# A change to a kernel

A Trainium2 kernel in raw Bass. Each change is traced through the code before it is run; then its result is given, and at the end why.

## The inputs

The reference program's inputs, by name, type and shape:

~~~text
L0_attn_x: float32 [8, 1024, 128]
L0_attn_ln_w: float32 [128]
L0_attn_ln_b: float32 [128]
L0_attn_in_proj_w: float32 [128, 800]
L0_attn_conv_w: float32 [512, 4]
L0_attn_conv_b: float32 [512]
L0_attn_dt_bias: float32 [32]
L0_attn_A_log: float32 [32]
L0_attn_D_skip: float32 [32]
L0_attn_rms_w: float32 [256]
L0_attn_out_proj_w: float32 [256, 128]
L0_attn_mlp_w1: float32 [128, 512]
L0_attn_mlp_b1: float32 [512]
L0_attn_mlp_w2: float32 [512, 128]
L0_attn_mlp_b2: float32 [128]
L0_ffn_Wr: float32 [128, 8]
L0_ffn_br: float32 [8]
L0_ffn_W1: float32 [8, 128, 512]
L0_ffn_b1: float32 [8, 512]
L0_ffn_W2: float32 [8, 512, 128]
L0_ffn_b2: float32 [8, 128]
~~~

## The kernel

This version passes the check below. Parts that the changes do not touch are left out, as marked.

~~~python
from contextlib import ExitStack
import concourse.bass as bass
from concourse import mybir
F32 = mybir.dt.float32
BF16 = mybir.dt.bfloat16
I32 = mybir.dt.int32
U32 = mybir.dt.uint32
ALU = mybir.AluOpType
ACT = mybir.ActivationFunctionType
AX = mybir.AxisListType
P = 128
SEQS, LEN, D = 8, 1024, 128
# ... lines 13 to 15 left out
HEADS, HD, INNER, STATE = 32, 8, 256, 128
TAPS = 4
HALO = TAPS - 1
XBLK = HALO + P
CONV = INNER + 2 * STATE
# ... lines 21 to 35 left out
def need(eng, sem, t, back=0):
    value = t + 1 - back
    if not isinstance(value, int) or value > 0:
        eng.wait_ge(sem, value)
carrier = [None]
def need_apart(eng, sem, t, back=0):
    need(eng, sem, t, back)
# ... lines 43 to 60 left out
def build(nc, x, ln_w, ln_b, in_proj_w, conv_w, conv_b, dt_bias, A_log, D_skip, rms_w, out_proj_w,
# ... lines 62 to 65 left out
    with ExitStack() as ctx:
        ctx.enter_context(nc.allow_non_contiguous_dma(reason="columns of a few hundred biases, one element a partition"))
        def sb(name, shape, dt=F32):
            return ctx.enter_context(nc.sbuf_tensor(name, shape, dt))
        stage_sems = []
        carrier[0] = nc.alloc_semaphore(name="carrier")
        def sem(name):
            s = nc.alloc_semaphore(name=name)
            stage_sems.append(s)
            return s
# ... lines 76 to 85 left out
        zrow = sb("zrow", [P, 8 * D])
        filled = nc.alloc_semaphore(name="filled")
        spilled = nc.alloc_semaphore(name="spilled")
        lnw = sb("lnw", [P, 1])
        lnb = sb("lnb", [P, 1])
        b1_col = sb("b1_col", [P, NF])
        brow = sb("brow", [P, EXPERTS])
        b2row = sb("b2row", [P, D])
        dskip = sb("dskip", [P, HEADS])
        w_in = sb("w_in", [P, CONV])
        tap_w = sb("tap_w", [P, 4, TAPS])
        tap_b = sb("tap_b", [P, 4])
        w_z = sb("w_z", [P, INNER])
        w_dt = sb("w_dt", [P, HEADS])
        w_out = sb("w_out", [P, 2, D])
        w_m1 = sb("w_m1", [P, FF])
        w_m2 = sb("w_m2", [P, NF, D])
        w_r = sb("w_r", [P, EXPERTS])
        mean = sb("mean", [P, TILES])
        rstd = sb("rstd", [P, TILES])
        ssq = sb("ssq", [P, TILES])
        token_of, choice_of = (sb(n, [P, COLS], U32) for n in ("token_of", "choice_of"))
        is_other, is_first = (sb(n, [P, COLS]) for n in ("is_other", "is_first"))
        logits = sb("logits", [P, TILES, EXPERTS])
        arena = sb("arena", [P, 72 * XBLK])
        xT = arena[:, :].rearrange("p (t c) -> p t c", c=XBLK)
        x1 = arena[:, 0:TILES * D].rearrange("p (t d) -> p t d", d=D)
        arena2 = sb("arena2", [P, TILES * ROWLEN])
        dec = arena2[:, 0:4 * TILES * HEADS].rearrange("p (f t h) -> p f t h", f=4, h=HEADS)
        pre, post, gapA, gapB = (dec[:, f] for f in range(4))
        rows = arena2[:, :].rearrange("p (t c) -> p t c", c=ROWLEN)
        arena3 = sb("arena3", [P, TILES * D])
        proj = arena3[:, :].rearrange("p (t d) -> p t d", d=D)
# ... lines 119 to 124 stand in the diff
        minus_m, mr = sb("minus_m", [P, TILES]), sb("mean_rstd", [P, TILES])
        with ExitStack() as st:
            st.callback(stage_over)
            def sbt(name, shape, dt=F32):
                return st.enter_context(nc.sbuf_tensor(name, shape, dt))
            def pst(name, shape):
                return st.enter_context(nc.psum_tensor(name, shape, F32))
            ONACT = 2
# ... lines 133 to 139 stand in the diff
            hc = sbt("n_hc", [P, SEQS - ONACT, D])
            stats = sbt("n_stats", [P, TILES, 6])
            sd2, scale2, sd1, shift2 = (sbt("n_" + n, [P, TILES]) for n in ("sd2", "scale2", "sd1", "shift2"))
# ... lines 143 to 148 left out
            alog, expa, aneg = (sbt("n_" + n, [P, HEADS]) for n in ("alog", "expa", "aneg"))
            pT = [pst(f"n_pT{k}", [P, 2, 512]) for k in range(2)]
            pR, pX = pst("n_pR", [P, 512]), pst("n_pX", [P, 512])
            pE = [pst(f"n_pE{k}", [P, 512]) for k in range(2)]
            pC = [pE[0][:, :], pE[1][:, :], pT[0][:, 0, :], pT[0][:, 1, :]]
            pG = [[pT[1][:, 0, :], pT[1][:, 1, :], pR[:, :], pX[:, :]], pC]
            s_x = [sem(f"n_x{g}") for g in range(STEPS)]
            (loaded, s_first, s_zrow, s_mask, s_ident, s_ones, s_masks, s_eps, s_stat, s_agg, s_root, s_sc, s_sh, s_hna, s_hc, s_hnp,
             s_turn, s_aff, s_halo, s_raw, s_raws, s_back, s_rawr, s_min, s_exp, s_ln, s_a, s_neg, s_dt, s_da, s_pc, s_post, s_pre,
             s_pg, s_gap, s_fin, s_all, s_fold) = (
                 sem("n_" + n) for n in (
# ... lines 160 to 166 stand in the diff
            def flat(f, q):
                return f[:, QT * q:QT * (q + 1), :].rearrange("p t h -> p (t h)")
            def flat_all(f):
                return f.rearrange("p t h -> p (t h)")
            @block.sync
# ... lines 172 to 182 stand in the diff
                         (brow[:, :], br.partition_broadcast(P)),
                         (b2row[:, :], mlp_b2.partition_broadcast(P)),
                         (w_m1[:, :], mlp_w1),
                         (w_m2[:, :, :], mlp_w2.rearrange("(c p) d -> p c d", p=P)),
                         (w_r[:, :], Wr)]
                assert len(loads) == LOADS
                for dst, src in loads:
                    sp.dma_start(dst, src).then_inc(loaded, 16)
                zeros = choice.rearrange("(n p r) d -> n p (r d)", p=P, r=8)
                sp.wait_ge(s_zrow, 1)
                for n in range(2 * TOKENS // (8 * P)):
                    sp.dma_start(zeros[n], zrow[:, :]).then_inc(filled, 16)
                sp.wait_ge(loaded, 16 * LOADS)
                need(sp, s_dt, QUARTERS - 1)
                sp.dma_start(decays[0], flat_all(dt)).then_inc(spilled, 16)
                need(sp, s_da, QUARTERS - 1)
                sp.dma_start(decays[1], flat_all(da)).then_inc(spilled, 16)
            @block.gpsimd
            def _(g_):
# ... lines 202 to 209 left out
                g_.memset(xT[:, 0:SEQS, 0:HALO], 0.0).then_inc(s_halo, 1)
# ... lines 211 to 229 left out
                def apply(g):
                    t = slice(SEQS * g + ONACT, SEQS * (g + 1))
                    wide = [P, SEQS - ONACT, D]
# ... lines 233 to 238 left out
                    g_.tensor_tensor(hn[:, g % 2, ONACT:SEQS, :], hc[:, :, :], scale2[:, t].unsqueeze(2).broadcast_to(wide),
                                     ALU.mult).then_inc(s_hnp, 1)
                def halo(g):
                    need(g_, s_aff, g)
                    g_.tensor_copy(xT[:, group(g + 1), 0:HALO], xT[:, group(g), P:XBLK]).then_inc(s_halo, 1)
# ... lines 244 to 254 left out
            def _(pe):
                def idle(count):
                    for _ in range(count):
                        pe.matmul(pE[1][:, :], ones[:, :], zrow[:, 0:512], start=True, stop=True)
                def turn(g):
                    need(pe, s_hna, g)
                    need(pe, s_hnp, g)
                    need(pe, s_aff, g, 2)
# ... lines 263 to 268 stand in the diff
                    for c in range(4):
                        t = QT * q + 4 * c
                        i = pe.matmul(pR[HEADS * c:HEADS * (c + 1), :], w_dt[:, :], xT[:, t:t + 4, HALO:XBLK], start=True, stop=True)
                    i.then_inc(s_raw, 1)
                def back(q):
                    need(pe, s_raws, q)
                    need(pe, s_rawr, q, 1)
                    by_tile = pX[:, :].rearrange("p (c j h) -> p j c h", c=4, h=HEADS)
                    for j in range(4):
                        i = pe.transpose(by_tile[:, j], raws[:, q % 2, P * j:P * (j + 1)], ident[:, :])
# ... lines 279 to 284 stand in the diff
                def gaps(h):
                    c0, c1, c2 = 2 * QC * h, 2 * QC * h + QC, 2 * QC * h + 2 * QC
                    da_all = flat_all(da)
# ... lines 288 to 294 left out
                    rows_of(3, c1 - QC // 2, c2 - QC // 2, 3, 0, True).then_inc(s_pg, 1)
                    pe.wait_ge(s_pg, 2 * h + 1)
# ... lines 297 to 303 left out
                    i.then_inc(s_pg, 1)
                pe.wait_ge(s_ones, 1)
                pe.wait_ge(s_zrow, 1)
                idle(WARM)
                pe.wait_ge(s_first, 16 * FIRST)
# ... lines 309 to 314 stand in the diff
                        back(g // 2 - 1)
                raw(QUARTERS - 1)
                back(QUARTERS - 1)
# ... lines 318 to 327 left out
            def _(a):
                first = [(lnw[:, :], ln_w.rearrange("(p a) -> p a", a=1)),
                         (lnb[:, :], ln_b.rearrange("(p a) -> p a", a=1)),
                         (w_dt[:, :], in_proj_w[:, INNER + CONV:INNER + CONV + HEADS]),
                         (dtb[:, :], dt_bias.partition_broadcast(P)),
                         (alog[:, :], A_log.partition_broadcast(P))]
                assert len(first) == FIRST
                for dst, src in first:
                    a.dma_start(dst, src).then_inc(s_first, 16)
                a.wait_ge(s_eps, 2)
                a.activation(warm[:, :], eps[:, :], ACT.Sqrt, bias=eps2[:, 0:1])
                def root(g):
                    need(a, s_agg, g)
                    a.activation(sd2[:, group(g)], mv[:, group(g), 1], ACT.Sqrt, bias=eps2[:, 0:1], scale=1.0 + EPS).then_inc(s_root, 1)
                def apply(g):
                    need(a, s_sh, g)
                    need(a, s_turn, g, 2)
                    for b in range(ONACT):
                        t = SEQS * g + b
                        i = a.activation(hn[:, g % 2, b, :], xall[:, t, :], ACT.Identity, bias=shift2[:, t:t + 1], scale=scale2[:, t:t + 1])
                    i.then_inc(s_hna, 1)
                def affine(g):
                    need(a, s_turn, g)
                    for h in range(2):
                        t = SEQS * g + 4 * h
# ... lines 353 to 358 stand in the diff
                    a.activation(raws[:, q % 2, :], pR[:, :], ACT.Copy).then_inc(s_raws, 1)
                def exp(q):
                    need(a, s_min, q)
                    a.activation(flat(work, q), flat(work, q), ACT.Exp).then_inc(s_exp, 1)
                def ln(q):
                    need(a, s_exp, q)
                    a.activation(flat(work, q), flat(work, q), ACT.Ln, bias=1.0).then_inc(s_ln, 1)
                def powers(q):
                    need(a, s_pc, q)
                    a.activation(flat(pre, q), pC[q], ACT.Exp, scale=-1.0).then_inc(s_pre, 1)
# ... lines 369 to 374 stand in the diff
                        a.wait_ge(s_first, 16 * FIRST)
                    if g >= 2:
                        affine(g - 2)
# ... lines 378 to 382 left out
                a.activation(sd1[:, :], mv[:, :, 1], ACT.Sqrt, bias=eps[:, 0:1]).then_inc(s_root, 1)
# ... lines 384 to 394 left out
                for h in range(2):
                    a.wait_ge(s_pg, 2 * h + 2)
                    for dst, q, bank in ((gapA, 2 * h, 0), (gapB, 2 * h, 1), (gapB, 2 * h + 1, 2), (gapA, 2 * h + 1, 3)):
                        a.activation(flat(dst, q), pG[h][bank], ACT.Exp).then_inc(s_gap, 1)
            @block.vector
            def _(v):
                def statistics(g):
                    v.wait_ge(s_x[g], 16)
                    for b in range(SEQS):
                        i = v.bn_stats(stats[:, SEQS * g + b, :], xall[:, SEQS * g + b, :])
                    i.then_inc(s_stat, 1)
                def moments(g):
                    need(v, s_stat, g)
                    for b in range(SEQS):
                        i = v.bn_aggr(mv[:, SEQS * g + b, :], stats[:, SEQS * g + b, :])
# ... lines 410 to 421 left out
                                    dtb[:, :].unsqueeze(1).broadcast_to([P, QT, HEADS]), ALU.add).then_inc(s_rawr, 1)
                def lesser(q):
# ... lines 424 to 429 stand in the diff
                                           op0=ALU.max, op1=ALU.add).then_inc(s_dt, 1)
                    need(v, s_dt, q)
# ... lines 432 to 436 left out
                for g in range(STEPS):
# ... lines 438 to 443 left out
                    if g == 6:
                        v.wait_ge(s_first, 16 * FIRST)
# ... lines 446 to 448 left out
                invert(STEPS - 1)
                shift(STEPS - 1)
# ... lines 451 to 456 stand in the diff
                v.tensor_scalar(aneg[:, :], expa[:, :], -1.0, None, ALU.mult).then_inc(s_neg, 1)
                biased(2)
                lesser(2)
# ... lines 460 to 465 stand in the diff
                for q in range(QUARTERS):
# ... lines 467 to 472 stand in the diff
            PAIRS = TILES // G2
            W = G2 * P
            WI = G2 * INNER
            BACK = SEQS // G2
            def sbt(name, shape, dt=F32):
# ... lines 478 to 484 stand in the diff
            bt = sbt("s_bt", [P, 2, W])
# ... lines 486 to 492 stand in the diff
            y2 = sbt("s_y2", [P, WI])
            zs = sbt("s_zs", [P, 2, WI])
            yg = sbt("s_yg", [P, 2, WI])
            sq = sbt("s_sq", [P, G2, INNER])
# ... lines 497 to 500 left out
            inverse = sbt("s_inverse", [P, 1])
            farthest = sbt("s_farthest", [P, 1])
# ... lines 503 to 511 stand in the diff
            s_far, s_ext, s_inv, s_all, s_row = (sem("s_" + n) for n in ("far", "ext", "inv", "all", "row"))
            s_xf, s_mr, s_mm = (sem("s_" + n) for n in ("xfirst", "mr", "mm"))
            block = st.enter_context(nc.Block())
# ... lines 515 to 523 left out
            def columns(m):
                return pU[m % 2][:, 0:G2 * XBLK].rearrange("p (t c) -> p t c", c=XBLK)
            def by_tile(ap):
                return ap.rearrange("p (t c) -> p t c", t=G2)
            def mine(p):
                q = G2 * (p % BACK)
                return state[:, q:q + G2, :].rearrange("p t c -> p (t c)")
            @block.sync
            def _(sp):
                sp.dma_start(x_first[:, :, :], x.rearrange("b (s p) d -> s p b d", p=P)[0]).then_inc(s_xf, 16)
            @block.gpsimd
            def _(g):
                def carry_a(p):
                    need(g, s_py, p, 3)
                    need(g, s_ua, p, 3)
                    need(g, s_st, p, BACK)
                    g.tensor_tensor(heads(sa[:, p % 3, :]), heads(mine(p)), spread(gapA, p), ALU.mult).then_inc(s_sa, 1)
                def scale(p):
                    need(g, s_xt, p)
                    need(g, s_py, p, 3)
                    g.tensor_tensor(heads(xa[:, p % 3, :]), heads(xt[:, p % 2, :]), spread(pre, p), ALU.mult).then_inc(s_xa, 1)
                def skip(p):
                    need(g, s_y2, p, 4)
                    g.tensor_tensor(dx[:, p % 4, :].rearrange("p (t h c) -> p t h c", t=G2, c=HD),
                                    xt[:, p % 2, :].rearrange("p (t h c) -> p t h c", t=G2, c=HD),
                                    dskip[:, :].unsqueeze(1).unsqueeze(3).broadcast_to([P, G2, HEADS, HD]), ALU.mult).then_inc(s_dx, 1)
                def gated(p):
                    need(g, s_y1, p)
                    need(g, s_dx, p)
                    need(g, s_yg, p, 1)
                    g.tensor_tensor(y2[:, :], y1[:, p % 2, :], dx[:, p % 4, :], ALU.add).then_inc(s_y2, 1)
                    need(g, s_y2, p)
                    need(g, s_zs, p)
                    need(g, s_sq, G2 * p + 1, 2 * G2)
                    need(g, s_pyt, p, 2)
                    g.tensor_tensor(yg[:, p % 2, :], y2[:, :], zs[:, p % 2, :], ALU.mult).then_inc(s_yg, 1)
# ... lines 560 to 589 stand in the diff
                def gram(p):
                    need(pe, s_bs, p)
                    need(pe, s_cs, p)
                    need(pe, s_zs, p, 2)
                    for t in range(G2):
                        r = slice(P * t, P * (t + 1))
                        i = pe.matmul(pG[:, r], bs[:, p % 2, r], cs[:, p % 3, r], start=True, stop=True)
                    i.then_inc(s_pg, 1)
                def project_z(p):
                    need(pe, s_gm, p + 1 if p + 1 < PAIRS else p)
                    for t in range(G2):
                        i = pe.matmul(pG[:, INNER * t:INNER * (t + 1)], xT[:, G2 * p + t, HALO:XBLK], w_z[:, :], start=True, stop=True)
                    i.then_inc(s_pz, 1)
                def states(p):
                    need(pe, s_bt, p)
                    need(pe, s_xa, p)
                    need(pe, s_st, p, 1)
                    for t in range(G2):
                        for c in range(2):
                            r = slice(CHUNK * c, CHUNK * (c + 1))
                            i = pe.matmul(pS[c][:, INNER * t:INNER * (t + 1)], bt[r, p % 2, P * t:P * (t + 1)],
                                          xa[r, p % 3, INNER * t:INNER * (t + 1)], start=True, stop=True)
                    i.then_inc(s_ps, 1)
                def outputs(p):
                    need(pe, s_gm, p)
                    need(pe, s_y1, p, 1)
                    for t in range(G2):
                        n = slice(INNER * t, INNER * (t + 1))
                        pe.matmul(pY[:, n], gm[:, p % 3, P * t:P * (t + 1)], xa[:, p % 3, n], start=(t == 0), stop=False,
                                  skip_group_check=True)
                    need(pe, s_sa, p)
                    need(pe, s_sb, p)
                    for t in range(G2):
                        n = slice(INNER * t, INNER * (t + 1))
                        for c, carried in enumerate((sa[:, p % 3, n], sB[:, p % 2, n])):
                            r = slice(CHUNK * c, CHUNK * (c + 1))
                            i = pe.matmul(pY[r, n], cs[:, p % 3, P * t + CHUNK * c:P * t + CHUNK * (c + 1)], carried, start=False, stop=True,
                                          skip_group_check=True)
                    i.then_inc(s_py, 1)
# ... lines 629 to 634 left out
                def out_project(p):
                    need(pe, s_yt, p)
                    for t in range(G2):
                        for c in range(2):
                            r = INNER * t + P * c
# ... lines 640 to 644 left out
                need(pe, s_bt, PAIRS - 1)
                pe.transpose(pTr[0:1, 0:P], farther[:, :], ident[:, :]).then_inc(s_row, 1)
            @block.scalar
# ... lines 648 to 653 stand in the diff
                            need(a, s_ptb, p, 2)
# ... lines 655 to 670 stand in the diff
                    need(a, s_ptx, p)
                    need(a, s_xa, p, 2)
                    need(a, s_dx, p, 2)
                    a.activation(xt[:, p % 2, :], pTr[:, 0:WI], ACT.Silu).then_inc(s_xt, 1)
                def silu_bt(p):
                    need(a, s_ptb, p)
                    need(a, s_ps, p, 2)
                    a.activation(bt[:, p % 2, :], pTr[:, 0:W], ACT.Silu).then_inc(s_bt, 1)
# ... lines 679 to 686 left out
                def squares(p):
                    for t in range(G2):
                        need(a, s_sq, G2 * p + t, G2)
                        a.activation(sq[:, t, :], yg[:, p % 2, INNER * t:INNER * (t + 1)], ACT.Square,
                                     accum_out=ssq[:, G2 * p + t:G2 * p + t + 1]).then_inc(s_sq, 1)
                def projected(p):
# ... lines 693 to 695 left out
                    a.activation(proj[:, G2 * p:G2 * (p + 1), :].rearrange("p t d -> p (t d)"), pO[:, 0:W], ACT.Copy).then_inc(s_o, 1)
                def residual_first(p):
# ... lines 698 to 703 left out
                    for i in range(2):
                        t = 2 * q + i
                        a.activation(res[:, q, i, :], x_first[:, t, :], ACT.Identity, bias=minus_m[:, t:t + 1], scale=rstd[:, t:t + 1])
                staged([(0, first_tap(0)), (0, first_tap(1)), (1, silu_b), (1, silu_c), (5, projected), (1, silu_x), (0, first_tap(2)),
                        (0, first_tap(3)), (1, silu_bt), (4, turned), (4, squares), (2, silu_z), (2, residual_first)])
            @block.vector
# ... lines 710 to 718 stand in the diff
                    return stage
                def mask(p):
                    need(v, s_pg, p)
                    need(v, s_py, p, 3)
                    v.tensor_tensor(by_tile(gm[:, p % 3, :]), by_tile(pG[:, 0:W]), causal[:, :].unsqueeze(1).broadcast_to([P, G2, P]),
                                    ALU.mult).then_inc(s_gm, 1)
                def add_a(p):
                    need(v, s_ps, p)
                    need(v, s_sa, p)
                    v.tensor_tensor(pS[0][:, 0:WI], sa[:, p % 3, :], pS[0][:, 0:WI], ALU.add).then_inc(s_ua, 1)
                def carry_b(p):
                    need(v, s_ua, p)
                    need(v, s_py, p, 2)
                    v.tensor_tensor(heads(sB[:, p % 2, :]), heads(pS[0][:, 0:WI]), spread(gapB, p), ALU.mult).then_inc(s_sb, 1)
                def add_b(p):
                    need(v, s_sb, p)
                    v.tensor_tensor(mine(p), sB[:, p % 2, :], pS[1][:, 0:WI], ALU.add).then_inc(s_st, 1)
                def scaled(p):
                    need(v, s_py, p)
                    need(v, s_y2, p, 2)
                    v.tensor_tensor(heads(y1[:, p % 2, :]), heads(pY[:, 0:WI]), spread(post, p), ALU.mult).then_inc(s_y1, 1)
                def extremes_of(p):
# ... lines 741 to 749 left out
                    if p == 15:
                        v.wait_ge(s_ext, 2)
                        v.reciprocal(inverse[:, :], extreme[:, 1:2]).then_inc(s_inv, 1)
# ... lines 753 to 760 stand in the diff
                v.wait_ge(s_all, 2)
                v.tensor_scalar(steep[0:1, :], farthest[0:1, :], STEEP, None, ALU.is_gt).then_inc(s_all, 1)
        is_steep = nc.values_load(steep[0:1, 0:1], min_val=0, max_val=1,
                                  skip_runtime_bounds_check_because="a comparison wrote it")
        with nc.If(is_steep > 0):
            with ExitStack() as st:
                st.callback(stage_over)
                def sbt(name, shape, dt=F32):
                    return st.enter_context(nc.sbuf_tensor(name, shape, dt))
                def pst(name, shape=[P, 512]):
                    return st.enter_context(nc.psum_tensor(name, shape, F32))
# ... lines 772 to 774 left out
                cv = sbt("g_cv", [P, 4, P])
                xs, bs, cs, bt, ud, ed, wt = (sbt("g_" + n, [P, P]) for n in ("xs", "bs", "cs", "bt", "ud", "ed", "wt"))
                gram_ = sbt("g_gram", [P, P])
                xt, zs, xd, xr, dx, y0, y1, y2, yg, sq, yt = (sbt("g_" + n, [P, INNER]) for n in (
                    "xt", "zs", "xd", "xr", "dx", "y0", "y1", "y2", "yg", "sq", "yt"))
                da_t, e_upto, e_after, e_all = (sbt("g_" + n, [P, HEADS]) for n in ("da", "eupto", "eafter", "eall"))
                state = sbt("g_state", [P, SEQS, INNER])
                decayed = sbt("g_decayed", [P, INNER])
                pU = [pst("g_pU0"), pst("g_pU1")]
                pTr, pG, pD, pY, pS, pO = (pst("g_" + n) for n in ("pTr", "pG", "pD", "pY", "pS", "pO"))
                (s_masks, s_const, s_done, s_u, s_tap, s_xs, s_b, s_c, s_z, s_pz, s_ptr, s_xt, s_bt, s_da, s_sums, s_exp, s_pg,
                 s_g, s_xd, s_xr, s_dx, s_ud, s_pd, s_ed, s_w, s_py, s_pi, s_ps, s_dec, s_ya, s_yb, s_yc, s_yg, s_pyt, s_yt,
                 s_po) = (sem("g_" + n) for n in (
                     "masks", "const", "done", "u", "tap", "xs", "b", "c", "z", "pz", "ptr", "xt", "bt", "da", "sums", "exp", "pg",
                     "g", "xd", "xr", "dx", "ud", "pd", "ed", "w", "py", "pi", "ps", "dec", "ya", "yb", "yc", "yg", "pyt", "yt",
                     "po"))
                s_dts = sem("g_dts")
                block = st.enter_context(nc.Block())
# ... lines 793 to 801 left out
                def _(sp):
                    sp.wait_ge(spilled, 32)
                    sp.dma_start(dts.rearrange("p t h -> p (t h)"), decays[0]).then_inc(s_dts, 16)
                    sp.dma_start(das.rearrange("p t h -> p (t h)"), decays[1]).then_inc(s_dts, 16)
# ... lines 806 to 815 left out
                def _(pe):
                    pe.wait_ge(s_masks, 4)
                    with pe.Fori(0, TILES) as t:
# ... lines 819 to 823 left out
                        i.then_inc(s_u, 1)
                        need(pe, s_xs, t)
                        pe.matmul(pG[:, P:P + INNER], xs[:, :], w_z[:, :], start=True, stop=True).then_inc(s_pz, 1)
                        pe.wait_ge(s_tap, 4 * t + 4)
# ... lines 828 to 839 left out
                        pe.matmul(pG[:, 0:P], bs[:, :], cs[:, :], start=True, stop=True).then_inc(s_pg, 1)
                        need_apart(pe, s_xd, t)
                        with pe.Fori(0, HEADS) as h:
# ... lines 843 to 846 left out
                            pe.matmul(pY[:, bass.ds(HD * h, HD)], wt[:, :], xd[:, bass.ds(HD * h, HD)],
                                      start=True, stop=True).then_inc(s_py, 1)
                        pe.matmul(pS[:, 0:INNER], cs[:, :], at_tile(state, t & (SEQS - 1)), start=True, stop=True).then_inc(s_pi, 1)
                        need(pe, s_xr, t)
                        need(pe, s_ya, t)
                        pe.matmul(pS[:, INNER:2 * INNER], bt[:, :], xr[:, :], start=True, stop=True).then_inc(s_ps, 1)
# ... lines 853 to 861 left out
                def _(a):
                    with a.Fori(0, TILES) as t:
                        need(a, s_u, t)
                        for m in range(4):
                            i = a.activation(cv[:, m, :], pU[m // 2][:, XBLK * (m % 2):XBLK * (m % 2) + P], ACT.Identity,
                                             bias=tap_b[:, m:m + 1], scale=tap_w[:, m, 0:1])
                        i.then_inc(s_tap, 1)
                        need(a, s_pz, t)
                        a.activation(zs[:, :], pG[:, P:P + INNER], ACT.Silu).then_inc(s_z, 1)
                        need(a, s_ptr, t)
                        a.activation(xt[:, :], pTr[:, 0:INNER], ACT.Silu).then_inc(s_xt, 1)
                        a.activation(bt[:, :], pTr[:, INNER:3 * P], ACT.Silu).then_inc(s_bt, 1)
                        a.activation(bs[:, :], cv[:, 2, :], ACT.Silu).then_inc(s_b, 1)
                        a.activation(cs[:, :], cv[:, 3, :], ACT.Silu).then_inc(s_c, 1)
# ... lines 876 to 889 left out
                def _(v):
                    v.memset(state[:, :, :], 0.0).then_inc(s_const, 1)
# ... lines 892 to 895 left out
                    with v.Fori(0, TILES) as t:
                        need(v, s_u, t)
                        v.tensor_copy(xs[:, :], xT[:, bass.ds(t, 1), HALO:XBLK].rearrange("p a c -> p (a c)")).then_inc(s_xs, 1)
                        v.tensor_copy(da_t[:, :], at_tile(das, t)).then_inc(s_da, 1)
                        for tap in range(1, TAPS):
                            v.wait_ge(s_tap, 4 * t + tap)
# ... lines 902 to 905 left out
                            i.then_inc(s_tap, 1)
                        need(v, s_xt, t)
                        v.tensor_tensor(heads(xd[:, :]), heads(xt[:, :]), over_channels(at_tile(dts, t)), ALU.mult).then_inc(s_xd, 1)
                        v.tensor_tensor(heads(dx[:, :]), heads(xt[:, :]), over_channels(dskip[:, :]), ALU.mult).then_inc(s_dx, 1)
# ... lines 910 to 920 left out
                        v.tensor_tensor(heads(y0[:, :]), heads(pS[:, 0:INNER]), over_channels(e_upto[:, :]), ALU.mult).then_inc(s_ya, 1)
                        need(v, s_ya, t)
                        v.tensor_tensor(y1[:, :], y0[:, :], pY[:, 0:INNER], ALU.add).then_inc(s_yb, 1)
                        need(v, s_yb, t)
                        v.tensor_tensor(y2[:, :], y1[:, :], dx[:, :], ALU.add).then_inc(s_yc, 1)
# ... lines 926 to 932 left out
                        v.tensor_tensor(mine, decayed[:, :], pS[:, INNER:2 * INNER], ALU.add).then_inc(s_done, 1)
        with ExitStack() as st:
# ... lines 935 to 937 left out
            def sbt(name, shape, dt=F32):
                return st.enter_context(nc.sbuf_tensor(name, shape, dt))
            def pst(name, shape=[P, 512]):
                return st.enter_context(nc.psum_tensor(name, shape, F32))
# ... lines 942 to 958 left out
            s_x = [sem(f"m_x{k}") for k in range(2)]
            (s_r, s_res, s_h0, s_h0b, s_pT, s_hT, s_ph, s_h1a, s_h1b, s_pm, s_at, s_un, s_x1, s_xl, s_keep, s_px, s_xlT, s_pl,
             s_lg, s_hn) = (sem("m_" + n) for n in (
                 "r", "res", "h0", "h0b", "pT", "hT", "ph", "h1a", "h1b", "pm", "at", "un", "xone", "xl", "keep", "px",
                 "xlT", "pl", "lg", "hn"))
            s_ph2 = sem("m_ph2")
            s_extra2 = sem("m_extra2")
            s_st = [sem(f"m_st{i}") for i in range(3)]
            s_var = [sem(f"m_var{i}") for i in range(3)]
            s_sd = [sem(f"m_sd{i}") for i in range(3)]
            s_rs = [sem(f"m_rs{i}") for i in range(3)]
# ... lines 970 to 974 left out
            def _(sp):
                for k in range(2):
                    sp.dma_start(rows[:, bass.ds(SEQS * k, SEQS), 0:D], x_v[k]).then_inc(s_x[k], 16)
                with sp.Fori(1, STEPS // 2) as j:
                    for k in range(2):
                        sp.wait_ge(s_x[k], 16 * j)
# ... lines 981 to 998 left out
            def _(a):
                def root(n):
                    def stage(g, m):
# ... lines 1002 to 1004 left out
                        a.activation(sd[:, n, k], mv[:, n, k, :, 1], ACT.Sqrt, bias=eps[:, 0:1]).then_inc(s_sd[n], 1)
# ... lines 1006 to 1015 left out
                def turned(g, m):
                    need(a, s_pT, g)
                    need(a, s_ph, g, NB)
                    a.activation(hT[:, m % NB, :], pT[:, 0:N], ACT.Identity, bias=lnb[:, 0:1], scale=lnw[:, 0:1]).then_inc(s_hT, 1)
                def relus(g, m):
                    need(a, s_pm, g, NB)
                    for half_, (ready, done) in enumerate(((s_ph, s_h1a), (s_ph2, s_h1b))):
                        need(a, ready, g)
                        for c in range(2 * half_, 2 * half_ + 2):
                            ins = a.activation(h1[:, m % NB, c, :], pH[half_][:, N * (c % 2):N * (c % 2 + 1)], ACT.Relu,
                                               bias=b1_col[:, c:c + 1])
# ... lines 1027 to 1031 left out
                a.activation(sd_y[:, :], ssq[:, :], ACT.Sqrt, bias=eps[:, 0:1], scale=1.0 / INNER).then_inc(s_extra2, 1)
                skewed8(a, [(0, centre_x), (1, root(0)), (7, root(1)), (10, root(2)), (3, turned), (12, turned_xl), (4, relus)])
            @block.vector
            def _(v):
                def x1_of(g):
                    return lambda i: x1[:, bass.ds(G * g + i, 1), :].rearrange("p a d -> p (a d)")
                def statistics(n, of):
                    def stage(g, m):
# ... lines 1040 to 1043 left out
                        ins.then_inc(s_st[n], 1)
# ... lines 1045 to 1146 left out
        with ExitStack() as st:
            st.callback(stage_over)
            def sbt(name, shape, dt=F32):
                return st.enter_context(nc.sbuf_tensor(name, shape, dt))
            def pst(name, shape=[P, 512]):
                return st.enter_context(nc.psum_tensor(name, shape, F32))
# ... lines 1153 to 1168 left out
            s_hot, s_mm, s_rows = sem("r_hot"), sem("r_mm"), sem("r_rows")
            s_here, s_high, s_low, s_bits = (sem("r_" + n) for n in ("here", "high", "low", "bits"))
# ... lines 1171 to 1185 left out
            s_c, s_v, s_ex, s_exp, s_q, s_pg, s_tot, s_end, s_off, s_pos, s_pi, s_go = (
                sem("r_" + n) for n in ("c", "v", "ex", "exp", "q", "pg", "tot", "end", "off", "pos", "pi", "go"))
            s_digit, s_cand, s_later, s_found, s_cnt_v, s_cnt_a, s_hi, s_low_i, s_lo, s_fine = (
                sem("r_" + n) for n in ("digit", "cand", "later", "found", "cnt_v", "cnt_a", "hi", "low_i", "lo", "fine"))
            LOW = 7
            COARSE, FINE = 10, 4
# ... lines 1192 to 1251 left out
            def _(sp):
                rows_d = table.rearrange("(p s b) c -> s p b c", s=STEPS, p=P)
                sp.wait_ge(s_go, 2)
                for step in range(STEPS):
                    sp.dma_start(rows_d[step], rows[:, SEQS * step:SEQS * (step + 1), :]).then_inc(s_rows, 16)
                sp.wait_ge(s_rows, 16 * STEPS)
            @block.scalar
            def _(a):
# ... lines 1260 to 1262 left out
                a.activation(lo[:, :], lo_i[:, :], ACT.Copy, scale=2.0 ** -LOW).then_inc(s_lo, 1)
                def counted_above(i):
                    need(a, s_cand, i)
                    a.wait_ge(*((s_hi, 1) if i < COARSE else (s_fine, 1)))
                    src = hi if i < COARSE else fine
# ... lines 1268 to 1272 left out
                def low_digit(j, k):
# ... lines 1274 to 1276 left out
                    a.activation(digits[:, k, :, 1, :], here[:, k], ACT.Identity, scale=own[:, 0:1]).then_inc(s_low, 1)
                sets(a, low_digit)
            @block.tensor
            def _(pe):
                for q in range(4):
                    pe.wait_ge(s_q, q + 1)
                    pe.transpose(pG[:, P * q:P * (q + 1)], gq[:, q, :], ident[:, :]).then_inc(s_pg, 1)
# ... lines 1284 to 1307 left out
            def _(v):
# ... lines 1309 to 1340 left out
                v.wait_ge(s_pg, 4)
# ... lines 1342 to 1347 left out
                def counts(i):
                    need(v, s_cand, i)
                    src = hi if i < COARSE else fine
# ... lines 1351 to 1451 left out
        with ExitStack() as st:
# ... lines 1453 to 1464 left out
            def sbt(name, shape, dt=F32):
                return st.enter_context(nc.sbuf_tensor(name, shape, dt))
            def pst(name, shape=[P, 512]):
                return st.enter_context(nc.psum_tensor(name, shape, F32))
# ... lines 1469 to 1491 left out
            s_in = [sem(f"c_in{g}") for g in range(GROUPS)]
            (s_ys2, s_st, s_var, s_nm, s_sd, s_rs, s_sh, s_yna, s_ot, s_out) = (
                sem("c_" + n) for n in ("ys", "st", "var", "minus", "sd", "rs", "shift", "yna", "ot", "out"))
# ... lines 1495 to 1510 left out
            s_we = [sem("e_we0"), sem("e_we1")]
            s_xg = [sem(f"e_xg{k}") for k in range(RING)]
            s_scat = [sem(f"e_scat{k}") for k in range(RING)]
            (s_rows, s_turned, s_bias, s_g1, s_g2, s_gate, s_pt, s_xgT, s_ph, s_h, s_po, s_o, s_pb, s_yo) = (
                sem("e_" + n) for n in ("rows", "turned", "bias", "g1", "g2", "gate", "pt", "xgT", "ph", "h", "po", "o", "pb", "yo"))
# ... lines 1516 to 1529 left out
            def _(sp):
                sp.dma_start(brows[0:EXPERTS * NF, :], b1.rearrange("e (c p) -> (e c) p", p=P)).then_inc(s_rows, 16)
                sp.dma_start(brows[EXPERTS * NF:NR, :], b2).then_inc(s_rows, 16)
                for e in range(EXPERTS):
                    if e >= 2:
                        need(sp, s_po, STEP * (e - 1) - 1)
                    sp.dma_start(we1[:, e % 2, :], W1[e]).then_inc(s_we[e % 2], 16)
                    sp.dma_start(we2[:, e % 2], W2[e].rearrange("(c p) d -> p c d", p=P)).then_inc(s_we[e % 2], 16)
                for n in range(TOTAL - RING, TOTAL):
                    sp.wait_ge(s_scat[n % RING], 16 * blocks_upto(n))
                def load(g):
                    sp.dma_start(ys[:, of_group(g)], part(first_v, g)).then_inc(s_in[g], 16)
                    sp.dma_start(yb[:, of_group(g)], part(other_v, g)).then_inc(s_in[g], 16)
                def store(g):
                    need(sp, s_ot, g)
                    sp.dma_start(part(out_v, g), ys[:, of_group(g)]).then_inc(s_out, 16)
                in_turn(GROUPS, [(0, load), (8, store)])
                sp.wait_ge(s_out, 16 * GROUPS)
# ... lines 1548 to 1613 left out
            def _(a):
                def silus(n):
                    need(a, s_po, n, 2)
                    w = P * sizes[n]
                    for c in range(NF):
                        f = NF * expert(n) + c
                        need(a, s_ph, NF * n + c)
                        a.activation(hb[:, n % 2, c, 0:w], pH[c][:, 0:w], ACT.Silu, bias=bcols[:, f:f + 1]).then_inc(s_h, 1)
                def outs(n):
# ... lines 1623 to 1626 left out
                    a.activation(oT[:, n % 2, 0:w], pO[:, 0:w], ACT.Identity, bias=bcols[:, f:f + 1]).then_inc(s_o, 1)
# ... lines 1628 to 1631 left out
                def rooted(g):
                    need(a, s_var, g)
                    w = widths[g]
                    a.activation(c_sd[:, g, 0:w], c_mv[:, g, 0:w, 1], ACT.Sqrt, bias=eps[:, 0:1]).then_inc(s_sd, 1)
# ... lines 1636 to 1643 left out
            def _(v):
# ... lines 1645 to 1666 left out
                def moments(g):
# ... lines 1668 to 1671 left out
                    ins.then_inc(s_st, 1)
# ... lines 1673 to 1703 left out
~~~

## The check

Each version is built for the chip and then run in the instruction-level simulator with its race detector on. The run must end, and the outputs must be finite and agree with the reference within bounds. A version can fail by a data race, a semaphore race, a deadlock, NaN or inf, wrong values, a read of memory that it has not written, or a refusal by the build. The simulator fills memory that was never written with NaN and refuses most reads of bytes that still belong to an earlier tile.

## Change 1, to the kernel above

~~~diff
--- before.py
+++ after.py
@@ -119,6 +119,8 @@
         tmp = arena3[:, :].rearrange("p (f t h) -> p f t h", f=4, h=HEADS)
         dt, da, tail, work = (tmp[:, f] for f in range(4))
         mv = sb("moments", [P, TILES, 2])
+        cv = sb("s_cv", [P, 2, 4, 2 * P])
+        state = sb("s_state", [P, SEQS, INNER])
         FRONT = 4
         x_first = sb("x_first", [P, SEQS, D])
         res = sb("m_res", [P, FRONT, 2, D])
@@ -133,7 +135,7 @@
             QUARTERS = STEPS // 2
             QT = TILES // QUARTERS
             QC = QT * HEADS
-            LOADS, FIRST = 13, 5
+            LOADS, FIRST, CONVS = 10, 5, 3
             WARM = 9
             xall = sbt("n_x", [P, TILES, D])
             hn = sbt("n_hn", [P, 2, SEQS, D])
@@ -160,7 +162,12 @@
                      "loaded", "first", "zrow", "mask", "ident", "ones", "masks", "eps", "stat", "agg", "root", "sc", "sh", "hna", "hc",
                      "hnp", "turn", "aff", "halo", "raw", "raws", "back", "rawr", "min", "exp", "ln", "a", "neg", "dt", "da", "pc", "post",
                      "pre", "pg", "gap", "fin", "all", "fold"))
+            s_convs, s_pu, s_whole, s_shifted = (sem("n_" + n) for n in ("convs", "pu", "whole", "shifted"))
             x_v = x.rearrange("b (s p) d -> s p b d", p=P)
+            def first_pair(f):
+                return f.rearrange("p (t c) -> p t c", t=2)
+            def first_u(m):
+                return pE[m // 2][:, 2 * P * (m % 2):2 * P * (m % 2 + 1)]
             block = st.enter_context(nc.Block())
             def group(g):
                 return slice(SEQS * g, SEQS * (g + 1))
@@ -172,11 +179,12 @@
             def _(sp):
                 for g in range(STEPS):
                     sp.dma_start(xall[:, group(g), :], x_v[g]).then_inc(s_x[g], 16)
+                for dst, src in ((w_in[:, :], in_proj_w[:, INNER:INNER + CONV]),
+                                 (tap_w[:, :, :], conv_w.rearrange("(m p) k -> p m k", p=P)),
+                                 (tap_b[:, :], conv_b.rearrange("(m p) -> p m", p=P))):
+                    sp.dma_start(dst, src).then_inc(s_convs, 16)
                 loads = [(wo[:, :, :], out_proj_w.rearrange("(c p) d -> p c d", p=P)),
                          (rmsw[:, :], rms_w.rearrange("(c p) -> p c", p=P)),
-                         (w_in[:, :], in_proj_w[:, INNER:INNER + CONV]),
-                         (tap_w[:, :, :], conv_w.rearrange("(m p) k -> p m k", p=P)),
-                         (tap_b[:, :], conv_b.rearrange("(m p) -> p m", p=P)),
                          (dskip[:, :], D_skip.partition_broadcast(P)),
                          (w_z[:, :], in_proj_w[:, 0:INNER]),
                          (b1_col[:, :], mlp_b1.rearrange("(c p) -> p c", p=P)),
@@ -263,6 +271,10 @@
                     for b in range(SEQS):
                         i = pe.transpose(pT[g % 2][:, b // 4, P * (b % 4):P * (b % 4 + 1)], hn[:, g % 2, b, :], ident[:, :])
                     i.then_inc(s_turn, 1)
+                def project_first(m):
+                    pe.wait_ge(s_convs, 16 * CONVS)
+                    need(pe, s_aff, 0)
+                    pe.matmul(first_u(m), w_in[:, P * m:P * (m + 1)], xT[:, 0:2, HALO:XBLK], start=True, stop=True).then_inc(s_pu, 1)
                 def raw(q):
                     need(pe, s_aff, 2 * q + 1)
                     need(pe, s_raws, q, 1)
@@ -279,6 +291,8 @@
                     i.then_inc(s_back, 1)
                 def sums(q):
                     need(pe, s_da, q)
+                    if q < 2:
+                        pe.wait_ge(s_shifted, 6 * (q + 1))
                     if q >= 2:
                         need(pe, s_aff, STEPS - 1)
                     pe.matmul(pC[q], centre[:, :], flat(da, q), start=True, stop=True).then_inc(s_pc, 1)
@@ -309,6 +323,8 @@
                 pe.wait_ge(s_ident, 1)
                 for g in range(STEPS):
                     turn(g)
+                    if 3 <= g < 7:
+                        project_first(g - 3)
                     if g >= 2 and g % 2 == 0:
                         raw(g // 2 - 1)
                     if g >= 3 and g % 2:
@@ -353,6 +369,10 @@
                         i = a.activation(xT[:, t:t + 4, HALO:XBLK], pT[g % 2][:, h, :].rearrange("p (t c) -> p t c", c=P),
                                          ACT.Identity, bias=lnb[:, 0:1], scale=lnw[:, 0:1])
                     i.then_inc(s_aff, 1)
+                def whole_tap(m):
+                    need(a, s_pu, m)
+                    a.activation(first_pair(cv[:, 0, m, :]), first_pair(first_u(m)), ACT.Identity,
+                                 bias=tap_b[:, m:m + 1], scale=tap_w[:, m, TAPS - 1:TAPS]).then_inc(s_whole, 1)
                 def kept(q):
                     need(a, s_raw, q)
                     need(a, s_back, q, 2)
@@ -369,6 +389,10 @@
                     a.activation(flat(post, q), pC[q], ACT.Exp).then_inc(s_post, 1)
                 for g in range(STEPS):
                     root(g)
+                    if g == 4:
+                        a.wait_ge(s_convs, 16 * CONVS)
+                    if g >= 4:
+                        whole_tap(g - 4)
                     if g >= 1:
                         apply(g - 1)
                     if g == 2:
@@ -424,6 +448,18 @@
                     need(v, s_rawr, q)
                     v.scalar_tensor_tensor(out=flat(work, q), in0=flat(dt, q), scalar=-1.0, in1=flat(dt, q),
                                            op0=ALU.mult, op1=ALU.min).then_inc(s_min, 1)
+                def shifted_taps(m0):
+                    need(v, s_whole, m0 + 1)
+                    k = 3 * m0
+                    for tap in range(TAPS - 2, -1, -1):
+                        by = TAPS - 1 - tap
+                        for m in (m0, m0 + 1):
+                            if by > 1:
+                                v.wait_ge(s_shifted, k - 1)
+                            to = first_pair(cv[:, 0, m, :])[:, :, by:P]
+                            v.scalar_tensor_tensor(out=to, in0=first_pair(first_u(m))[:, :, 0:P - by], scalar=tap_w[:, m, tap:tap + 1], in1=to,
+                                                   op0=ALU.mult, op1=ALU.add).then_inc(s_shifted, 1)
+                            k += 1
                 def decay(q):
                     need(v, s_ln, q)
                     v.scalar_tensor_tensor(out=flat(dt, q), in0=flat(dt, q), scalar=0.0, in1=flat(work, q),
@@ -451,6 +487,8 @@
                 biased(1)
                 lesser(1)
                 v.tensor_copy(mean[:, :], mv[:, :, 0]).then_inc(s_all, 1)
+                v.wait_ge(s_convs, 16 * CONVS)
+                shifted_taps(0)
                 need(v, s_root, STEPS)
                 v.reciprocal(rstd[:, :], sd1[:, :]).then_inc(s_all, 1)
                 v.wait_ge(s_a, 1)
@@ -460,6 +498,7 @@
                 v.wait_ge(loaded, 16 * LOADS)
                 for c in range(2):
                     v.tensor_scalar(w_out[:, c, :], wo[:, c, :], rmsw[:, c:c + 1], None, ALU.mult).then_inc(s_fold, 1)
+                shifted_taps(2)
                 v.wait_ge(s_neg, 1)
                 biased(3)
                 lesser(3)
@@ -467,6 +506,7 @@
                     decay(q)
                 for q in range(QUARTERS):
                     weighted(q)
+                v.memset(state[:, :, :], 0.0)
         with ExitStack() as st:
             st.callback(stage_over)
             G2 = 2
@@ -478,7 +518,6 @@
                 return st.enter_context(nc.sbuf_tensor(name, shape, dt))
             def pst(name, shape=[P, 512]):
                 return st.enter_context(nc.psum_tensor(name, shape, F32))
-            cv = sbt("s_cv", [P, 2, 4, W])
             bs = sbt("s_bs", [P, 2, W])
             cs = sbt("s_cs", [P, 3, W])
             xt = sbt("s_xt", [P, 2, WI])
@@ -486,7 +525,6 @@
             xa = sbt("s_xa", [P, 3, WI])
             dx = sbt("s_dx", [P, 4, WI])
             gm = sbt("s_gm", [P, 3, W])
-            state = sbt("s_state", [P, SEQS, INNER])
             sa = sbt("s_sa", [P, 3, WI])
             sB = sbt("s_sb", [P, 2, WI])
             y1 = sbt("s_y1", [P, 2, WI])
@@ -503,9 +541,9 @@
             pU = [pst("s_pU0"), pst("s_pU1")]
             pS = [pst("s_pSa"), pst("s_pSb")]
             pTr, pG, pY, pO = (pst("s_" + n) for n in ("pTr", "pG", "pY", "pO"))
-            (s_z0, s_ptx, s_ptb, s_xt, s_bt, s_bs, s_cs, s_pg, s_gm, s_xa, s_dx, s_ps, s_sa, s_ua, s_sb, s_st, s_py, s_y1,
+            (s_ptx, s_ptb, s_xt, s_bt, s_bs, s_cs, s_pg, s_gm, s_xa, s_dx, s_ps, s_sa, s_ua, s_sb, s_st, s_py, s_y1,
              s_y2, s_pz, s_zs, s_yg, s_sq, s_pyt, s_yt, s_po, s_o) = (sem("s_" + n) for n in (
-                 "zero", "ptx", "ptb", "xt", "bt", "bs", "cs", "pg", "gm", "xa", "dx", "ps", "sa", "ua", "sb", "st", "py", "y1",
+                 "ptx", "ptb", "xt", "bt", "bs", "cs", "pg", "gm", "xa", "dx", "ps", "sa", "ua", "sb", "st", "py", "y1",
                  "y2", "pz", "zs", "yg", "sq", "pyt", "yt", "po", "o"))
             s_u, s_tap0, s_tap1, s_tap2, s_tap3 = ([sem(f"s_{n}{m}") for m in range(4)] for n in ("u", "ta", "tb", "tc", "td"))
             s_tap = [s_tap0, s_tap1, s_tap2, s_tap3]
@@ -560,30 +598,31 @@
                 g.tensor_tensor(mr[:, :], mean[:, :], rstd[:, :], ALU.mult).then_inc(s_mr, 1)
                 g.wait_ge(s_mr, 1)
                 g.tensor_scalar(minus_m[:, :], mr[:, :], -1.0, None, ALU.mult).then_inc(s_mm, 1)
-                g.wait_ge(s_z0, 1)
                 staged([(1, carry_a), (1, scale), (3, gated), (1, skip)])
             @block.tensor
             def _(pe):
                 def project(m):
                     def stage(p):
+                        if p == 0:
+                            return
                         if m < 2:
-                            need(pe, s_tap[3][m + 2], p, 1)
+                            need(pe, s_tap[3][m + 2], p, 2)
                         else:
-                            need(pe, s_tap[3][m - 2], p)
+                            need(pe, s_tap[3][m - 2], p, 1)
                         pe.matmul(pU[m % 2][:, 0:G2 * XBLK], w_in[:, P * m:P * (m + 1)],
                                   xT[:, G2 * p:G2 * (p + 1), :].rearrange("p t c -> p (t c)"), start=True, stop=True).then_inc(s_u[m], 1)
                     return stage
                 def turn_x(p):
                     need(pe, s_bt, p, 1)
-                    need(pe, s_tap[3][0], p)
-                    need(pe, s_tap[3][1], p)
+                    need(pe, s_tap[3][0], p, 1)
+                    need(pe, s_tap[3][1], p, 1)
                     for t in range(G2):
                         for m in range(2):
                             i = pe.transpose(pTr[:, INNER * t + P * m:INNER * t + P * (m + 1)], cv[:, p % 2, m, P * t:P * (t + 1)], ident[:, :])
                     i.then_inc(s_ptx, 1)
                 def turn_b(p):
                     need(pe, s_xt, p)
-                    need(pe, s_tap[3][2], p)
+                    need(pe, s_tap[3][2], p, 1)
                     for t in range(G2):
                         i = pe.transpose(pTr[:, P * t:P * (t + 1)], cv[:, p % 2, 2, P * t:P * (t + 1)], ident[:, :])
                     i.then_inc(s_ptb, 1)
@@ -648,6 +687,8 @@
             def _(a):
                 def first_tap(m):
                     def stage(p):
+                        if p == 0:
+                            return
                         if m < 2:
                             need(a, s_ptx, p, 2)
                         elif m == 2:
@@ -655,16 +696,16 @@
                             need(a, s_bs, p, 2)
                         else:
                             need(a, s_cs, p, 2)
-                        need(a, s_u[m], p)
+                        need(a, s_u[m], p, 1)
                         a.activation(by_tile(cv[:, p % 2, m, :]), columns(m)[:, :, 0:P], ACT.Identity,
                                      bias=tap_b[:, m:m + 1], scale=tap_w[:, m, 0:1]).then_inc(s_tap[0][m], 1)
                     return stage
                 def silu_b(p):
-                    need(a, s_tap[3][2], p)
+                    need(a, s_tap[3][2], p, 1)
                     need(a, s_pg, p, 2)
                     a.activation(bs[:, p % 2, :], cv[:, p % 2, 2, :], ACT.Silu).then_inc(s_bs, 1)
                 def silu_c(p):
-                    need(a, s_tap[3][3], p)
+                    need(a, s_tap[3][3], p, 1)
                     need(a, s_py, p, 3)
                     a.activation(cs[:, p % 3, :], cv[:, p % 2, 3, :], ACT.Silu).then_inc(s_cs, 1)
                 def silu_x(p):
@@ -710,9 +751,11 @@
             def _(v):
                 def taps(m0):
                     def stage(p):
+                        if p == 0:
+                            return
                         for tap in range(1, TAPS):
                             for m in (m0, m0 + 1):
-                                need(v, s_tap[tap - 1][m], p)
+                                need(v, s_tap[tap - 1][m], p, 1)
                                 v.scalar_tensor_tensor(out=by_tile(cv[:, p % 2, m, :]), in0=columns(m)[:, :, tap:tap + P],
                                                        scalar=tap_w[:, m, tap:tap + 1], in1=by_tile(cv[:, p % 2, m, :]),
                                                        op0=ALU.mult, op1=ALU.add).then_inc(s_tap[tap][m], 1)
@@ -753,8 +796,6 @@
                     if p == 16:
                         v.wait_ge(s_inv, 1)
                         v.tensor_tensor(farther[:, :], inverse[:, :], extreme[:, 0:1], ALU.max).then_inc(s_all, 1)
-                v.memset(state[:, :, :], 0.0).then_inc(s_z0, 1)
-                v.wait_ge(s_z0, 1)
                 staged([(0, extremes_of), (0, taps(0)), (1, mask), (3, scaled), (0, taps(2)), (2, add_a), (2, carry_b), (2, add_b)])
                 v.wait_ge(s_row, 1)
                 v.tensor_reduce(farthest[0:1, :], pTr[0:1, 0:P], AX.X, ALU.max).then_inc(s_all, 1)
~~~

### Trace

**Step 1. Hunks in order.**
- `cv` (2·4·256·4 = 8192 B a partition) and `state` (8·256·4 = 8192 B) move from the second stage to the outer scope.
- `LOADS` goes from 13 to 10, and `CONVS = 3` is new.
- New semaphores `s_convs, s_pu, s_whole, s_shifted`; new views `first_pair` and `first_u` (halves of banks `pE[0]`, `pE[1]`).
- Sync: `w_in`, `tap_w`, `tap_b` load on `s_convs`.
- Tensor: `project_first(m)` is new; `sums(q)` for q < 2 waits on `s_shifted`; the loop calls `project_first(g - 3)` for g = 3..6.
- Scalar: `whole_tap(m)` is new, called at g >= 4 before `apply(g - 1)`.
- Vector: `shifted_taps(0)`, `shifted_taps(2)` and a memset of `state` at the stage's end.
- Second stage: `s_z0`, its waits and its memset go; pair 0 skips project, first_tap and taps, and counts on `s_u` and `s_tap` shift by one.

**Step 2. Loads.** Is `LOADS` still right? Three entries leave the old list of 13, so 10 remain: `wo`, `rmsw`, `dskip`, `w_z`, `b1_col`, `brow`, `b2row`, `w_m1`, `w_m2`, `w_r`. The assertion holds. The three moved transfers give `s_convs` 48 in all, and every reader waits for 16·3 = 48, the full count, so partial completions cannot satisfy the wait.

**Step 3. Arithmetic of the first pair.** Does the split convolution match? `whole_tap` writes bias + w[3]·u for all 128 columns of each tile. `shifted_taps` then adds w[2]·u shifted by 1, w[1] by 2 and w[0] by 3, over `by:P`. Tiles 0 and 1 belong to step 0, whose halo `xT[:, 0:SEQS, 0:HALO]` is memset to 0, so leaving the halo out changes nothing. The matmul's moving operand is 2·128 = 256 fp32 columns, which is half a 2 KiB bank. The arithmetic agrees.

**Step 4. `s_shifted` by hand.** For m0 = 0, k = 0 and 1 have by = 1 and wait only on `s_whole` >= 2. k = 2 waits for 1, k = 3 for 2, k = 4 for 3, k = 5 for 4. Each waits for the previous update of the same m. For m0 = 2, k starts at 6, and k = 8 waits for 7. `sums(0)` waits for 6 and `sums(1)` for 12, so those matmuls do not overwrite `pE[0]` or `pE[1]` early. These counts close.

**Step 5. The tensor queue.** When can `project_first(0)` issue? The loop is
`turn(g)` then `if 3 <= g < 7: project_first(g - 3)`.
At g = 3, `turn(3)` stands ahead of `project_first(0)`, and it starts with `need(pe, s_hna, 3)`. `need` waits for t + 1 - back, so the value is 4. The semaphore waits on the engine's stream stand in order: the Trainium skill's PSUM page says matmuls start and complete in program order, with only weight loads pulled ahead. Therefore `project_first(0)` cannot raise `s_pu` before `s_hna` reaches 4.

**Step 6. Who raises `s_hna`?** On scalar, `apply(g)` ends in `i.then_inc(s_hna, 1)`, once after its two activations. The loop calls `apply(g - 1)` if g >= 1:
- g = 1: apply(0), `s_hna` = 1.
- g = 2: apply(1), `s_hna` = 2.
- g = 3: apply(2), `s_hna` = 3.
- g = 4: apply(3), `s_hna` = 4.

So the fourth increment belongs to scalar trip g = 4.

**Step 7. What stands before apply(3) in trip 4?** The order is `root(4)`, `a.wait_ge(s_convs, 48)`, `whole_tap(0)`, then `apply(3)`. `whole_tap(0)` begins with `need(a, s_pu, 0)`, which waits for `s_pu` >= 1. The only printed increment of `s_pu` is at the end of `project_first`, and its first call is that of step 5. Scalar's queue is strict FIFO by the skill's PSUM page, so apply(3) cannot pass the blocked wait.

The chain is: `whole_tap(0)` needs `project_first(0)`; that follows `turn(3)`; `turn(3)` needs apply(3); apply(3) follows `whole_tap(0)`. It is a closed cycle over two engines.

**Step 8. Could another line break the cycle?** Is there an earlier `project_first`? No: the guard starts at g = 3. Does `turn(3)` come after it? No, the diff's context prints `turn(g)` first. Might `s_hna` hold more than 3 by then? Its increment appears in `apply` alone on scalar; the gpsimd half uses `s_hnp`. The left-out lines after the scalar loop are reached only once the loop has finished. `need` drops a wait only when the value is not positive; here the values are 4 and 1. Nothing printed breaks the cycle.

The trips before it run. At scalar g = 2 and 3, `affine(0)` and `affine(1)` need `s_turn` 1 and 2, given by `turn(0)` and `turn(1)`, which need only apply(0) and apply(1). Tensor reaches `turn(3)` and scalar reaches trip 4.

**Step 9. Bank sharing.** `project_first(1)` writes the other half of `pE[0]`, with no wait on `s_whole` for m = 0, so does it overlap the read by `whole_tap(0)`? Its `turn(4)` needs apply(4), which on scalar stands after `whole_tap(1)`, behind the same kind of cycle. Since `project_first(0)` is never issued, this access is not reached.

**Step 10. Second stage and legality.** With pair 0 skipped, `need(..., p, 1)` waits for p, which is the number of increments after pairs 1..p; at p = 0 it waits for nothing. `need(pe, s_tap[3][m + 2], p, 2)` waits for p - 1, the taps of pair p - 1. These agree. The new operands are fp32; scalar and vector read PSUM and write SBUF, both allowed. The total of SBUF cannot be formed from the printed lines.

**Step 11. Weighing.** The cycle of steps 5 to 8 is met on every schedule, early in the first stage, before any output is written and before any new bank sharing. The forecast is that scalar blocks at `whole_tap(0)` and tensor at `turn(3)`, and the run does not end.

Verdict before the run: it deadlocks (chance of passing: 2 in 100).

### Result

The version deadlocked.

~~~text
DeadlockException: Deadlock detected!
simulate(): machine quiescent with 15 timeline(s) still parked — deadlock:
  Core 0: ACT waits for PE, PE waits for ACT.
  The program has branches, so an instruction said to be still to come may never run.
  Core 0: ACT is stuck at I-436 (Activation, kernel.py:374): n_pu (Sem150) is 0 and must be >= 1. PE I-270 (Matmult, kernel.py:277) would add 1, but comes 10 instructions after I-259, where PE is stuck; 3 more 
~~~

## Trying a fix

Steps 5 to 8 found it: ACT stuck at I-436 with n_pu (Sem150) 0 is `whole_tap(0)`, while PE stands at I-259, before project_first's I-270. The message is cut after "3 more". The repair must put `whole_tap(g - 4)` behind `apply(g - 1)`.

~~~diff
--- before.py
+++ after.py
@@ -392,6 +392,4 @@
                     if g == 4:
                         a.wait_ge(s_convs, 16 * CONVS)
-                    if g >= 4:
-                        whole_tap(g - 4)
                     if g >= 1:
                         apply(g - 1)
@@ -400,4 +398,6 @@
                     if g >= 2:
                         affine(g - 2)
+                        if g >= 4:
+                            whole_tap(g - 4)
                     if g >= 4 and g % 2 == 0:
                         kept(g // 2 - 2)
~~~

In trip 4, `apply(3)` now precedes `whole_tap(0)`, so `turn(3)` and `project_first(0)` can run; trips 5 to 7 follow the same order. `project_first(1)` follows `turn(4)`, whose `apply(4)` stands after `whole_tap(0)`, so the shared bank stays ordered; likewise for m = 3. Left-out calls of `kept`, likely early enough for `back(0)` and `back(1)`, and any later `idle` writing `pE[1]` are the remaining risks. Chance of passing: 80 in 100.

The patched version passed the check.

The run confirms that the new order ends with right outputs; the patched version was not run on a chip. The patch cures the fault and keeps every part of the change; it gives up only `whole_tap`'s place ahead of `apply` and `affine`. "The repair must put" is too strong: calling `project_first(g - 3)` before `turn(g)` would open the cycle as well. The try calls the calls of `kept` left out, but the context of its own diff prints them: `kept(0)` stands in trip 4 and `kept(1)` in trip 6, each after the `whole_tap` of its trip. `whole_tap(0)` and `whole_tap(2)` need `project_first(0)` and `project_first(2)`, which tensor issues ahead of `back(0)` and `back(1)`, so no new cycle arises there. Whether a later `idle` writes `pE[1]` does rest on left-out lines, and only the passing run speaks for it.

## Why change 1 failed

The rule that decides the case is that a wait must not stand ahead of the work on its own queue that its producer needs. It comes from the code's order together with the Trainium skill's PSUM page: ScalarE's queue is strict FIFO and matmuls keep program order. Before the change, the scalar loop had no `whole_tap` ahead of `apply`. A chip would hang too; this was not run there.

The trace in hindsight. The forecast was right, and for the true cause. Step 7 decided it, with steps 5 and 6 fixing the count and its source.

Step 8 has one false clause: turn(0) and turn(1) "need only apply(0) and apply(1)". They also have `need(pe, s_hnp, g)`, so gpsimd's half is needed. The cycle does not depend on it.

Step 9's bank doubt stays harmless in the patched version: project_first(1) follows turn(4), which needs apply(4), which follows whole_tap(0) on scalar. The trace named no second fault, and the passing run showed none. The space total that step 10 left open is settled too: the failing version was built and reached the simulator, and the patched version has the same allocations.

To carry over. When a new producer and consumer are added to loops on two engines that already hand work to each other, write down each engine's order for every trip of the new pair and check that the producer stands ahead of any wait that needs, directly or through a third engine, work the other engine issues after the consumer.
